# Tanh-based routing weights written by ScalarE, earlier softmax-sum reciprocals, and the fourth probability copy moved from VectorE to ScalarE

A Trainium2 kernel in raw Bass, reviewed for correctness before it was run.

## The reference

~~~python
import numpy as np
import jax
import jax.numpy as jnp
def _softmax(x, axis=-1):
    return jax.nn.softmax(x, axis=axis)
def _gelu(x):
    return jax.nn.gelu(x, approximate=True)
def _silu(x):
    return jax.nn.silu(x)
def _sigmoid(x):
    return jax.nn.sigmoid(x)
def _layernorm(x, axis=-1, eps=1e-05):
    m = jnp.mean(x, axis=axis, keepdims=True)
    v = jnp.var(x, axis=axis, keepdims=True)
    return (x - m) / jnp.sqrt(v + eps)
def _scatter_add(tgt, idx, src, axis=0):
    return tgt.at[idx].add(src)
def _segment_sum(src, seg, n):
    return jax.ops.segment_sum(src, seg, n)
kernel_name = 'mk_adj_ffn_d1_adj_r2_a7053f'
def setup_inputs(seed: int=0):
    np.random.seed(seed)
    _w = jnp.asarray
    def _rec_inputs():
        import jax
        import jax.numpy as jnp
        _gk = jax.random.key(seed)
        x = -0.0005207 + 1.001 * jax.random.normal(jax.random.fold_in(_gk, 1), (16, 512, 128), jnp.float32)
        _a = jax.random.bernoulli(jax.random.fold_in(_gk, 2), 0.0078125, (16, 512, 512))
        adj = _a.astype(jnp.int32)
        return (x, adj)
    x, adj = _rec_inputs()
    def _L0_gnn_setup():
        import jax, jax.numpy as jnp
        import numpy as np
        B, N, F_IN, F_OUT = (1, 4096, 128, 128)
        ALPHA = 0.2
        NEG_INF = -9000000000000000.0
        key = jax.random.key(seed)
        ks = jax.random.split(key, 8)
        feat = jax.random.normal(ks[0], (B, N, F_IN), dtype=jnp.float32)
        adj = jax.random.randint(ks[1], (B, N, N), 0, 2, dtype=jnp.int32)
        s = 1.414 * (6.0 / (F_IN + F_OUT)) ** 0.5
        W = jax.random.uniform(ks[2], (F_IN, F_OUT), minval=-s, maxval=s, dtype=jnp.float32)
        a_1 = jax.random.normal(ks[3], (F_OUT, 1), dtype=jnp.float32) * 0.1
        a_2 = jax.random.normal(ks[4], (F_OUT, 1), dtype=jnp.float32) * 0.1
        a_12 = jax.random.normal(ks[5], (F_OUT, F_OUT), dtype=jnp.float32) * (1.0 / F_OUT ** 0.5)
        W_1 = jax.random.uniform(ks[6], (F_IN, F_OUT), minval=-s, maxval=s, dtype=jnp.float32)
        W_2 = jax.random.uniform(ks[7], (F_IN, F_OUT), minval=-s, maxval=s, dtype=jnp.float32)
        return {'feat': feat, 'adj': adj, 'W': W, 'a_1': a_1, 'a_2': a_2, 'a_12': a_12, 'W_1': W_1, 'W_2': W_2}
    _L0_gnn_all = _L0_gnn_setup()
    _L0_gnn_in = {k: v for k, v in _L0_gnn_all.items() if k in ('W', 'a_1', 'a_2', 'a_12', 'W_1', 'W_2')}
    del _L0_gnn_all
    def _L0_ffn_setup():
        import jax, jax.numpy as jnp
        import numpy as np
        B, S, H, F, E, K = (8, 2048, 128, 256, 16, 2)
        EPS = 1e-05
        key = jax.random.key(seed)
        ks = jax.random.split(key, 9)
        sc = 0.02
        return {'x': jax.random.normal(ks[0], (B, S, H), dtype=jnp.float32), 'gate_w': jax.random.normal(ks[1], (H, E), dtype=jnp.float32) * sc, 'gate_b': jnp.zeros((E,), dtype=jnp.float32), 'w1': jax.random.normal(ks[2], (E, H, F), dtype=jnp.float32) * sc, 'b1': jnp.zeros((E, F), dtype=jnp.float32), 'w2': jax.random.normal(ks[3], (E, F, H), dtype=jnp.float32) * sc, 'b2': jnp.zeros((E, H), dtype=jnp.float32), 'gamma': jnp.ones((H,), dtype=jnp.float32), 'beta': jnp.zeros((H,), dtype=jnp.float32)}
    _L0_ffn_all = _L0_ffn_setup()
    _L0_ffn_in = {k: v for k, v in _L0_ffn_all.items() if k in ('gate_w', 'gate_b', 'w1', 'b1', 'w2', 'b2', 'gamma', 'beta')}
    del _L0_ffn_all
    return {'x': x, 'adj': adj, 'L0_gnn_W': _L0_gnn_in['W'], 'L0_gnn_a_1': _L0_gnn_in['a_1'], 'L0_gnn_a_2': _L0_gnn_in['a_2'], 'L0_gnn_a_12': _L0_gnn_in['a_12'], 'L0_gnn_W_1': _L0_gnn_in['W_1'], 'L0_gnn_W_2': _L0_gnn_in['W_2'], 'L0_ffn_gate_w': _L0_ffn_in['gate_w'], 'L0_ffn_gate_b': _L0_ffn_in['gate_b'], 'L0_ffn_w1': _L0_ffn_in['w1'], 'L0_ffn_b1': _L0_ffn_in['b1'], 'L0_ffn_w2': _L0_ffn_in['w2'], 'L0_ffn_b2': _L0_ffn_in['b2'], 'L0_ffn_gamma': _L0_ffn_in['gamma'], 'L0_ffn_beta': _L0_ffn_in['beta']}
def reference(x, adj, L0_gnn_W, L0_gnn_a_1, L0_gnn_a_2, L0_gnn_a_12, L0_gnn_W_1, L0_gnn_W_2, L0_ffn_gate_w, L0_ffn_gate_b, L0_ffn_w1, L0_ffn_b1, L0_ffn_w2, L0_ffn_b2, L0_ffn_gamma, L0_ffn_beta):
    import jax
    import jax.numpy as jnp
    def _L0_gnn_ref(feat, adj, W, a_1, a_2, a_12, W_1, W_2):
        import jax, jax.numpy as jnp
        import numpy as np
        B, N, F_IN, F_OUT = (1, 4096, 128, 128)
        ALPHA = 0.2
        NEG_INF = -9000000000000000.0
        h = jnp.matmul(feat, W)
        Ax = jnp.matmul(h, a_1)
        Ay = jnp.matmul(h, a_2)
        A_xy = jnp.matmul(jnp.matmul(h, a_12), jnp.swapaxes(h, 1, 2))
        logits = jnp.swapaxes(Ax, 1, 2) + Ay + A_xy
        e = jax.nn.leaky_relu(logits, negative_slope=ALPHA)
        e = jnp.where(adj > 0, e, NEG_INF)
        attention = jax.nn.softmax(e, axis=-1)
        h_prime = jnp.matmul(attention, feat)
        h_out = jnp.matmul(feat, W_1) + jnp.matmul(h_prime, W_2)
        return jax.nn.elu(h_out)
    def _L0_ffn_ref(x, gate_w, gate_b, w1, b1, w2, b2, gamma, beta):
        import jax, jax.numpy as jnp
        import numpy as np
        B, S, H, F, E, K = (8, 2048, 128, 256, 16, 2)
        EPS = 1e-05
        gate_logits = x @ gate_w + gate_b
        topk_vals, topk_idx = jax.lax.top_k(gate_logits, K)
        topk_w = jax.nn.softmax(topk_vals, axis=-1)
        h = jax.nn.relu(jnp.einsum('bsh,ehf->bsef', x, w1) + b1)
        expert_out = jnp.einsum('bsef,efh->bseh', h, w2) + b2
        sel = jnp.take_along_axis(expert_out, topk_idx[:, :, :, None], axis=2)
        moe = jnp.sum(topk_w[..., None] * sel, axis=2)
        y = x + moe
        mu = jnp.mean(y, axis=-1, keepdims=True)
        var = jnp.var(y, axis=-1, keepdims=True)
        return (y - mu) / jnp.sqrt(var + EPS) * gamma + beta
    x = x + _L0_gnn_ref(_layernorm(x, axis=-1), adj, L0_gnn_W, L0_gnn_a_1, L0_gnn_a_2, L0_gnn_a_12, L0_gnn_W_1, L0_gnn_W_2)
    x = x + _L0_ffn_ref(_layernorm(x, axis=-1), L0_ffn_gate_w, L0_ffn_gate_b, L0_ffn_w1, L0_ffn_b1, L0_ffn_w2, L0_ffn_b2, L0_ffn_gamma, L0_ffn_beta)
    return x
_drawn_inputs = setup_inputs
def setup_inputs(seed=0):
    import zlib
    import numpy as np
    out = dict(_drawn_inputs(seed))
    spreads = {'L0_ffn_gate_b': (0.0, 0.334),
     'L0_ffn_b1': (0.0, 0.8),
     'L0_ffn_b2': (0.0, 0.308),
     'L0_ffn_gamma': (1.0, 0.2),
     'L0_ffn_beta': (0.0, 0.1)}
    factors = {'L0_gnn_a_2': 5.115, 'L0_ffn_w1': 4.955, 'L0_ffn_w2': 3.901}
    for name, (base, spread) in spreads.items():
        noise = np.random.default_rng([zlib.crc32(name.encode()), seed]).standard_normal(out[name].shape)
        drawn = base * np.exp(spread * noise) if base else spread * noise
        out[name] = jnp.asarray(drawn.astype(out[name].dtype))
    for name, factor in factors.items():
        out[name] = (out[name] * factor).astype(out[name].dtype)
    return out
~~~

## The kernel before

This version passed the check below.

Parts that the change does not touch are left out, as marked.

~~~python
from contextlib import ExitStack
import concourse.bass as bass
from concourse import mybir
F32 = mybir.dt.float32
BF16 = mybir.dt.bfloat16
I32 = mybir.dt.int32
U32 = mybir.dt.uint32
ALU = mybir.AluOpType
ACT = mybir.ActivationFunctionType
AX_X = mybir.AxisListType.X
P = 128
ALPHA = 0.2
NEG_INF = -9e15
EPS = 1e-5
FAR = 1 << 20
def graph_attention_and_routed_experts(nc, x, adj, W, a_1, a_2, a_12, W_1, W_2, gate_w, gate_b, w1, b1, w2, b2,
                                       gamma, beta, out):
    G, N, D = x.shape
    TPG = N // P
    TILES = G * TPG
    TOK = G * N
    E, _, F = w1.shape
    FC = F // P
    K = 2
    assert D == P and N == 512 and FC == 2 and E == 16
    META = 2
    ROW = D + META
    BIN = TOK + P
    PAD_ROW = E * BIN
    TU = 16
    XS = 16
    WS = 12
    NB = 8
    XT = TOK * K // P + E
    XC = 2
    XB = 8
    XP = XT // XC
    assert XT % TU == 0
    TURNS = XT // TU
    assert 2 * (TURNS - 1) == G
    YB = 4
    OB = 4
    VB = 4
    RB = 4
    bins = nc.dram_tensor("expert_bins", (PAD_ROW + P, ROW), F32, kind="Internal").ap()
    results = nc.dram_tensor("expert_results", (TOK * K, D), F32, kind="Internal").ap()
    with ExitStack() as ctx:
        def sb(name, shape, dt=F32):
            return ctx.enter_context(nc.sbuf_tensor(name, shape, dt))
        def sem(name):
            return ctx.enter_context(nc.semaphore(name))
        bank = [ctx.enter_context(nc.psum_tensor(f"bank{i}", [P, 512], F32)) for i in range(8)]
# ... lines 53 to 58 left out
        tile_no = sb("tile_no", [P, XC])
        ones = sb("ones", [P, P])
        half = sb("half", [P, 2 * TPG])
        pad_rows = sb("pad_rows", [P, ROW])
# ... lines 63 to 66 left out
        WT = sb("WT", [P, D])
# ... lines 68 to 75 left out
        gate_bias = sb("gate_bias", [P, E])
        w2_sb = sb("w2_sb", [P, E * FC * D])
        b1_rows = sb("b1_rows", [E * FC, P])
        b1_cols = sb("b1_cols", [P, E * FC])
        b2_all = sb("b2_all", [P, E * D])
        gamma_all = sb("gamma_all", [P, D])
        beta_all = sb("beta_all", [P, D])
        x_sb = sb("x_sb", [P, TILES, D])
        token2 = sb("token2", [P, K, TILES], U32)
        row_min = sb("row_min", [P, TPG])
        row_sum = sb("row_sum", [P, TILES])
        gap = sb("gap", [P, TPG])
        gate_exp = sb("gate_exp", [P, TPG])
        gate_sum = sb("gate_sum", [P, TPG])
        with ExitStack() as graph_only:
            adj_sb = graph_only.enter_context(nc.sbuf_tensor("adj_sb", [P, TPG, N], I32))
            no_edge = graph_only.enter_context(nc.sbuf_tensor("no_edge", [P, TPG, N], BF16))
            relu4 = graph_only.enter_context(nc.sbuf_tensor("relu4", [P, 2, N], F32))
            prob = graph_only.enter_context(nc.sbuf_tensor("prob", [P, TPG, N], F32))
        yy = sb("yy", [P, YB, TPG, K * D])
        outn = sb("outn", [P, OB, TPG, D])
        feat = sb("feat", [P, TPG, D])
        featT = sb("featT", [P, 2, N])
        qT = sb("qT", [P, 2, N])
        vh = sb("vh", [P, 2, TPG, 2 * D])
        probT = sb("probT", [P, 2, N])
        z = sb("z", [P, TPG, D])
        z_exp = sb("z_exp", [P, TPG, D])
        rinv = sb("rinv", [P, TPG])
        bn = sb("bn", [P, 2 * TPG, 6])
        mv = sb("mv", [P, 2 * TPG, 2])
        var_eps = sb("var_eps", [P, 2 * TPG])
        rstd = sb("rstd", [P, 2 * TPG])
        feat_shift = sb("feat_shift", [P, TPG])
        row_out = sb("row_out", [P, RB, K, TPG, ROW])
        slots = sb("slots", [P, RB, TPG, K], U32)
        x2T = sb("x2T", [P, N])
        logit = sb("logit", [P, TPG, E])
# ... lines 114 to 124 left out
        PADC = 8
# ... lines 126 to 149 left out
        s_mv1, s_mv2 = sem("feat_variances_made"), sem("row_variances_made")
        s_rs1, s_rs2 = sem("feat_rstd_made"), sem("row_rstd_made")
        s_row_out, s_row_kept, s_slots = sem("row_out_copied"), sem("row_kept"), sem("slot_steps")
        s_pow = [sem("feat_rstd_step"), sem("row_rstd_step")]
        s_feat, s_x2n = sem("feat_made"), sem("rows_made")
        s_ft, s_ft_sb = sem("featT_done"), sem("featT_copied")
        s_qt, s_qt_sb = sem("qT_done"), sem("qT_copied")
        s_logit, s_fshift = sem("logits_done"), sem("feat_shift_made")
        s_hv, s_hv_sb = sem("vh_done"), sem("vh_copied")
        s_s, s_relu, s_em, s_exp = sem("scores_done"), sem("relu_made"), sem("masked_logits_made"), sem("prob_made")
        s_pt, s_pte, s_pto = sem("probT_done"), sem("probT_even_copied"), sem("probT_odd_copied")
        s_pv, s_z, s_e = sem("pv_done"), sem("z_made"), sem("elu_exp_made")
        s_zs = sem("z_steps")
        s_x2t, s_x2t_sb = sem("x2T_done"), sem("x2T_copied")
        s_gate = sem("gate_steps")
        s_member, s_rank, s_slot = sem("member_made"), sem("rank_done"), sem("slots_made")
        s_bin = [sem(f"rows_in_bins_{r}") for r in range(RB)]
        s_tab, s_tab_done, s_pad = sem("table_steps"), sem("table_made"), sem("padding_written")
        s_diag, s_spread = sem("table_diagonals_made"), sem("table_spread")
        s_padrow = sem("pad_tile_written")
        s_xg = [sem(f"tokens_loaded_{u}") for u in range(XS)]
        s_tx, s_xgt = sem("xgT_done"), sem("xgT_copied")
        s_mm1, s_hr = sem("hidden_done"), sem("hidden_relu_made")
        s_w1 = [sem(f"expert_w1_loaded_{u}") for u in range(WS)]
        s_mm2, s_y = sem("expert_out_done"), sem("expert_out_made")
        s_sc = [sem(f"results_scattered_{u}") for u in range(XS)]
        s_gap, s_gexp, s_biased = sem("gap_made"), sem("gate_exp_made"), sem("bias_added")
        s_yy = [sem(f"results_loaded_{u}") for u in range(YB)]
        s_fvar = sem("final_var_made")
        s_sum, s_fs, s_beta = sem("tokens_summed"), sem("final_stats"), sem("beta_added")
        s_shift = sem("final_shift_made")
        s_fg, s_fmv, s_frs, s_fn, s_fo = sem("gamma_used"), sem("final_var"), sem("final_rstd"), sem("final_normed"), sem("final_made")
        s_out = sem("out_stored")
        s_settled = {name: sem(f"waited_{name}") for name in ("Pool", "DVE")}
        def wait_for(eng, s, value):
            if not isinstance(value, int) or value > 0:
                eng.wait_ge(s, value)
        def settle(eng):
            eng.sem_inc(s_settled[eng.engine.name], 1)
        def tiles_of(array, k):
            return array[:, k * TPG:(k + 1) * TPG] if isinstance(k, int) else array[:, bass.ds(k * TPG, TPG)]
        def xg_of(k):
# ... lines 192 to 195 left out
        def tile_at(array, k, i):
            t = k * TPG + i
            return array[:, bass.ds(t, 1)] if not isinstance(t, int) else array[:, t:t + 1]
        class Steps:
            def __init__(self, eng, s, turn, each, done=0):
                self.eng, self.s, self.turn, self.each, self.n = eng, s, turn, each, done
            def did(self, ins):
                ins.then_inc(self.s, 1)
                self.n += 1
            def wait(self):
                self.eng.wait_ge(self.s, self.turn * self.each + self.n)
            def end(self):
# ... lines 208 to 238 left out
                    self.fetch(t // TU + 1)
        LAG = 3
        def xT_of(t):
            return bank[t % NB][:, 0:P]
        def hidden_of(t, c):
            return bank[t % NB][:, (1 + c) * P:(2 + c) * P]
        def out_psum(t):
            return bank[t % NB][:, 3 * P:3 * P + D]
        def free_registers(eng, regs):
            for r in regs:
                eng.free_register(r)
        LATE = 5
        GATE_STEPS, SLOT_STEPS = 3, 3
        def bin_wait(eng, g):
            if g >= 0:
                eng.wait_ge(s_bin[g % RB], 16 * K * TPG * (g // RB + 1))
        block = ctx.enter_context(nc.Block())
        @block.sync
        def _(sp):
            x_v = x.rearrange("g (i p) d -> g p i d", p=P)
            adj_v = adj.rearrange("g (i p) j -> g p i j", p=P)
            def bcast(v, n):
                return v.rearrange("(a n) -> a n", a=1).to_broadcast((P, n))
            def load_x(g):
                sp.dma_start(xg_of(g), x_v[g]).then_inc(s_x[g % 3], 16)
# ... lines 264 to 333 left out
        def _(pool):
# ... lines 335 to 357 left out
            def rstds(o, n, made, done):
                pool.wait_ge(made, n)
                settle(pool)
                nc.gpsimd.tensor_scalar(var_eps[:, o:o + TPG], mv[:, o:o + TPG, 1:2].rearrange("p a b -> p (a b)"), EPS,
                                        None, ALU.add).then_inc(s_pow[o // TPG], 1)
                pool.wait_ge(s_pow[o // TPG], n)
                if o == 0:
# ... lines 365 to 367 left out
            def scatter_row(g, i, j):
                r = g % RB
                nc.gpsimd.indirect_dma_start(bins, bass.IndirectOffsetOnAxis(ap=slots[:, r, i, j:j + 1], axis=0),
                                             row_out[:, r, j, i, :], None).then_inc(s_bin[r], 16)
            def after_masked(k, i):
                if has(k, 0):
                    pool.wait_ge(s_em, k * TPG + i + 1)
            def after_prob(k, n):
                if has(k, 0):
                    pool.wait_ge(s_exp, k * TPG + n)
            def body(k, b, h):
                if has(k, 4):
                    pool.wait_ge(s_slot, k - 3)
                    pool.wait_ge(s_row_out, k - 3)
                    settle(pool)
# ... lines 383 to 413 left out
            def gamma_product(g):
                pool.wait_ge(s_fn, g + 1)
                nc.gpsimd.tensor_tensor(outn[:, g % OB, :, :], outn[:, g % OB, :, :],
                                        gamma_all[:, :].rearrange("p (a d) -> p a d", a=1).to_broadcast((P, TPG, D)),
                                        ALU.mult).then_inc(s_fg, 1)
            pool.wait_ge(s_late, 16 * LATE)
            for g in range(G + 1):
# ... lines 421 to 427 left out
        def _(act):
# ... lines 429 to 441 left out
            copied(nc.scalar.copy(u2[:, :], bank[1][:, D + 1:D + 2]))
            def pt_copy(g, i):
                n = g * TPG + i
                act.wait_ge(s_pt, n + 1)
                wait_for(act, s_pv, n - 1)
                nc.scalar.copy(probT[:, i % 2, :], bank[2 + i % 2][:, :]).then_inc(s_pto if i % 2 else s_pte, 1)
            def relu(k, i):
                act.wait_ge(s_s, k * TPG + i + 1)
                nc.scalar.activation(relu4[:, i % 2, :], bank[i % 2][:, :], ACT.Relu, scale=4.0).then_inc(s_relu, 1)
            def exps(k, i):
                act.wait_ge(s_em, k * TPG + i + 1)
                nc.scalar.activation(prob[:, i, :], prob[:, i, :], ACT.Exp, bias=row_min[:, i:i + 1], scale=-1.0,
                                     accum_out=tile_at(row_sum, k, i)).then_inc(s_exp, 1)
            def elu_exp(g):
                act.wait_ge(s_z, g + 1)
                nc.scalar.activation(z_exp[:, :, :], z[:, :, :], ACT.Exp).then_inc(s_e, 1)
            def rows_copy(g):
                act.wait_ge(s_x2t, g + 1)
# ... lines 460 to 467 left out
            def features_copy(g, b):
                act.wait_ge(s_ft, g + 1)
                nc.scalar.activation(featT[:, b, :], bank[4][:, :], ACT.Identity, bias=ones[:, 0:1]).then_inc(s_ft_sb, 1)
            def queries_copy(g, b):
                act.wait_ge(s_qt, g + 1)
                if g == 0:
                    act.wait_ge(s_u1, 2)
                nc.scalar.activation(qT[:, b, :], bank[5][:, :], ACT.Identity, bias=u1[:, :]).then_inc(s_qt_sb, 1)
            def rows_out(g):
                act.wait_ge(s_x2n, g + 1)
                nc.scalar.copy(row_out[:, g % RB, 1, :, 0:D], row_out[:, g % RB, 0, :, 0:D]).then_inc(s_row_out, 1)
            def features(g):
                act.wait_ge(s_fshift, g + 1)
                wait_for(act, s_ft, g)
                for c in range(TPG):
                    last = nc.scalar.activation(feat[:, c, :], x_sb[:, g * TPG + c, :], ACT.Identity,
                                                bias=feat_shift[:, c:c + 1], scale=rstd[:, c:c + 1])
                last.then_inc(s_feat, 1)
            def gate_exps(g):
                act.wait_ge(s_gap, g + 1)
                wait_for(act, s_slot, g)
                nc.scalar.activation(gate_exp[:, :], gap[:, :], ACT.Exp).then_inc(s_gexp, 1)
            def body(k, b, h):
                if has(k, 0):
                    relu(k, 0)
                if has(k, 1):
                    pt_copy(k - 1, 0)
                if has(k, 0):
                    relu(k, 1)
                    exps(k, 0)
                if has(k, 3):
                    rows_copy(k - 3)
                if has(k, 1):
                    pt_copy(k - 1, 1)
                if has(k, 0):
                    products_copy(k, b)
                if has(k, 1):
                    pt_copy(k - 1, 2)
                if has(k, 2):
                    elu_exp(k - 2)
                if has(k, 0):
                    exps(k, 1)
                    relu(k, 2)
                if k == 0:
                    features(1)
                if has(k, -1):
                    features_copy(k + 1, 1 - b)
                if has(k, 3):
                    rows_out(k - 3)
                    gate_exps(k - 3)
                if has(k, 0):
                    relu(k, 3)
                    exps(k, 3)
                if has(k, -1):
                    queries_copy(k + 1, 1 - b)
                if has(k, 0):
                    exps(k, 2)
                if has(k, -2) and k != -1:
                    features(k + 2)
            turns(body)
            act.wait_ge(s_tab, 1)
            at, regs = int_registers(act, base_i, E // 2, E // 2, PAD_ROW)
            for e in range(E // 2):
                act.dma_start(bins[bass.ds(at[e], P), :], pad_rows[:, :]).then_inc(s_pad, 16)
            free_registers(act, regs)
# ... lines 533 to 540 left out
            def hidden_relu(t):
# ... lines 542 to 544 left out
                for c in range(FC):
                    r = nc.scalar.activation(hidT[:, t % NB, c * P:(c + 1) * P], hidden_of(t, c), ACT.Relu,
                                             bias=b1_cols[:, bass.ds(e * FC + c, 1)])
                r.then_inc(s_hr, 1)
            for step in range(XT + LAG):
# ... lines 550 to 554 left out
            def normalise(g):
                act.wait_ge(s_shift, g + 1)
                wait_for(act, s_fo, g - OB + 1)
                for i in range(TPG):
                    r = nc.scalar.activation(outn[:, g % OB, i, :], bank[4 + g % 4][:, i * P:(i + 1) * P], ACT.Identity,
                                             bias=shift[:, g % VB, i:i + 1], scale=final_rstd[:, g % VB, i:i + 1])
                r.then_inc(s_fn, 1)
            for g in range(G):
                normalise(g)
        @block.tensor
        def _(pe):
# ... lines 566 to 578 left out
            pe.wait_ge(s_wt_sb, 5)
            mm(bank[1][:, 2 * D:2 * D + 1], ones[:, :], u1[:, :], start=True, stop=True).then_inc(s_wt, 1)
            pe.wait_ge(s_M, 3)
            mm(bank[0][:, 0:1], M_sb[:, :], ones[:, 0:1], start=True, stop=True).then_inc(s_wt, 1)
            def prob_transposes(g, i):
                pe.wait_ge(s_exp, g * TPG + i + 1)
                wait_for(pe, s_pto if i % 2 else s_pte, g * 2 + i // 2)
                for c in range(TPG):
                    last = nc.tensor.transpose(bank[2 + i % 2][:, c * P:(c + 1) * P], prob[:, i, c * P:(c + 1) * P],
                                               ident[:, :])
                last.then_inc(s_pt, 1)
            def scores(k, b, i):
                if i == 0:
# ... lines 592 to 596 left out
            def values(g, b, i):
                if i == 0:
                    wait_for(pe, s_z, g)
                    pe.wait_ge(s_hv_sb, 2 * g + 2)
                pe.wait_ge(s_pto if i % 2 else s_pte, g * 2 + i // 2 + 1)
                for c in range(TPG):
                    last = mm(bank[6][:, i * P:(i + 1) * P], probT[:, i % 2, c * P:(c + 1) * P], vh[:, b, c, 0:D],
                              start=(c == 0), stop=(c == TPG - 1))
                last.then_inc(s_pv, 1)
            def ranks(g):
                pe.wait_ge(s_member, g + 1)
# ... lines 608 to 624 left out
            def rows_transposes(g):
                pe.wait_ge(s_x2n, g + 1)
                wait_for(pe, s_slot, g)
                for c in range(TPG):
                    last = nc.tensor.transpose(bank[7][:, c * P:(c + 1) * P], row_out[:, g % RB, 0, c, 0:D], ident[:, :])
# ... lines 630 to 692 left out
            def x_transpose(t):
                pe.wait_ge(s_xg[t % XS], 16 * (t // XS + 1))
                wait_for(pe, s_biased, t - NB + 1)
                nc.tensor.transpose(xT_of(t), xg[:, t % XS, 0:D], ident[:, :]).then_inc(s_tx, 1)
            def first(t):
# ... lines 698 to 709 left out
            for step in range(XT + 2 * LAG):
# ... lines 711 to 715 left out
                if step < XT:
                    x_transpose(step)
            pe.wait_ge(s_biased, XT)
            for g in range(G):
                pe.wait_ge(s_yy[g % YB], 16 * (g // YB + 1))
# ... lines 721 to 726 left out
        def _(dve):
            V = nc.vector
# ... lines 729 to 731 left out
            def mask(k):
                dve.wait_ge(s_adj, 16 * (k + 1))
                wait_for(dve, s_s, k * TPG)
                V.tensor_scalar(no_edge[:, :, :], adj_sb[:, :, :], 0.0, NEG_INF, ALU.is_le, ALU.mult).then_inc(s_mask, 1)
            def stats(k, o, s_stats, s_made):
                settle(dve)
# ... lines 738 to 741 left out
                settle(dve)
                for i in range(TPG):
                    last = V.bn_aggr(mv[:, o + i, :], bn[:, o + i, :])
                last.then_inc(s_made, 1)
            V.memset(mv[:, :, :], 1.0).then_inc(s_bn, 1)
            dve.wait_ge(s_bn, 1)
            def scores(k, i):
                dve.wait_ge(s_relu, k * TPG + i + 1)
                wait_for(dve, s_pt, (k - 1) * TPG + i + 1)
                settle(dve)
                V.tensor_tensor_reduce(prob[:, i, :], bank[i % 2][:, :], relu4[:, i % 2, :], -ALPHA, 3e38,
                                       ALU.add, ALU.min, row_min[:, i:i + 1]).then_inc(s_em, 1)
            def pt_copy(g, i):
                n = g * TPG + i
                dve.wait_ge(s_pt, n + 1)
                wait_for(dve, s_pv, n - 1)
                V.tensor_copy(probT[:, i % 2, :], bank[2 + i % 2][:, :]).then_inc(s_pto, 1)
            def elu_parts(g, b):
                zs = Steps(dve, s_zs, g, 3)
                dve.wait_ge(s_pv, (g + 1) * TPG)
                zs.did(V.reciprocal(rinv[:, :], tiles_of(row_sum, g)))
                zs.wait()
                for i in range(TPG):
                    last = V.scalar_tensor_tensor(out=z[:, i, :], in0=bank[6][:, i * P:(i + 1) * P],
                                                  scalar=rinv[:, i:i + 1], in1=vh[:, b, i, D:2 * D], op0=ALU.mult,
                                                  op1=ALU.add)
                last.then_inc(s_z, 1)
            def elu_sum(g):
                zs = Steps(dve, s_zs, g, 3, 1)
                dve.wait_ge(s_z, g + 1)
                zs.did(V.scalar_tensor_tensor(out=xg_of(g), in0=z[:, :, :], scalar=0.0, in1=xg_of(g),
                                              op0=ALU.max, op1=ALU.add))
                dve.wait_ge(s_e, g + 1)
                zs.wait()
                zs.did(V.scalar_tensor_tensor(out=xg_of(g), in0=z_exp[:, :, :], scalar=1.0, in1=xg_of(g),
                                              op0=ALU.min, op1=ALU.add))
                zs.wait()
                zs.end()
            def feature_shift(g):
                dve.wait_ge(s_rs1, g + 1)
                wait_for(dve, s_feat, g)
                V.scalar_tensor_tensor(out=feat_shift[:, :], in0=mv[:, 0:TPG, 0:1].rearrange("p a b -> p (a b)"), scalar=-1.0,
                                       in1=rstd[:, 0:TPG], op0=ALU.mult, op1=ALU.mult).then_inc(s_fshift, 1)
            def rows(g):
                dve.wait_ge(s_rs2, g + 1)
                bin_wait(dve, g - RB)
                for i in range(TPG):
                    last = V.tensor_scalar(row_out[:, g % RB, 0, i, 0:D], xt(g, i), mv[:, TPG + i, 0:1],
                                           rstd[:, TPG + i:TPG + i + 1], ALU.subtract, ALU.mult)
                last.then_inc(s_x2n, 1)
            def query_weights():
                dve.wait_ge(s_wt_sb, 5)
                dve.wait_ge(s_wt, 3)
                V.tensor_reduce(M_rows[:, 0:1], bank[2][:, 0:D], AX_X, ALU.add).then_inc(s_M, 1)
                dve.wait_ge(s_M, 1)
                V.tensor_scalar(M_rows[:, 1:2], M_rows[:, 0:1], u2[:, 0:1], -1.0 / D, ALU.subtract, ALU.mult).then_inc(s_M, 1)
                dve.wait_ge(s_M, 2)
                V.tensor_scalar(M_sb[:, :], bank[2][:, 0:D], M_rows[:, 1:2], None, ALU.add).then_inc(s_M, 1)
            def query_bias():
                dve.wait_ge(s_wt, 4)
                V.scalar_tensor_tensor(out=u1[:, :], in0=bank[1][:, 2 * D:2 * D + 1], scalar=-1.0 / D, in1=u1[:, :],
                                       op0=ALU.mult, op1=ALU.add).then_inc(s_u1, 1)
                V.scalar_tensor_tensor(out=W21[:, :], in0=bank[3][:, 0:2 * D], scalar=-1.0 / D, in1=W21[:, :],
                                       op0=ALU.mult, op1=ALU.add).then_inc(s_W21, 1)
                dve.wait_ge(s_wt, 5)
                dve.wait_ge(s_u1, 1)
# ... lines 808 to 811 left out
            def body(k, b, h):
                if k == -2:
                    first_stats(0)
                    query_weights()
                    feature_shift(0)
                    query_bias()
                    return
                if k == -1:
                    mask(0)
                    first_stats(1)
                    return
                if has(k, 0):
                    scores(k, 0)
                if has(k, 2):
                    elu_parts(k - 2, b)
                if has(k, 0):
                    scores(k, 1)
                if k == 0:
                    feature_shift(1)
                if has(k, -2):
                    first_stats(k + 2)
                if has(k, 3):
                    gate(k - 3)
                if has(k, 2):
                    elu_sum(k - 2)
                    stats(k - 2, TPG, s_bn2, s_mv2)
                if has(k, 0):
                    scores(k, 2)
                    scores(k, 3)
                if has(k, 1):
                    pt_copy(k - 1, 3)
                if has(k, 3):
                    slot(k - 3)
                if has(k, -2):
                    feature_shift(k + 2)
                if has(k, -1):
                    mask(k + 1)
                if has(k, 2):
                    rows(k - 2)
            def gate(g):
                s = Steps(dve, s_gate, g, GATE_STEPS)
                dve.wait_ge(s_logit, g + 1)
                if g == 0:
                    dve.wait_ge(s_gate_w, 16 * 2)
                s.did(V.tensor_tensor(logit[:, :, :], bank[7][:, E:E + TPG * E].rearrange("p (a e) -> p a e", a=TPG),
                                      gate_bias[:, :].rearrange("p (a e) -> p a e", a=1).to_broadcast((P, TPG, E)), ALU.add))
                s.wait()
                settle(dve)
                for i in range(TPG):
                    last = V.max(top[:, i, :], logit[:, i, :])
                s.did(last)
                s.wait()
                settle(dve)
                for i in range(TPG):
                    V.max_index(top_no[:, i, :], top[:, i, :], logit[:, i, :])
                wait_for(dve, s_gexp, g)
                V.tensor_tensor(gap[:, :], top[:, :, 1:2].rearrange("p a b -> p (a b)"),
                                top[:, :, 0:1].rearrange("p a b -> p (a b)"), ALU.subtract).then_inc(s_gap, 1)
                dve.wait_ge(s_gap, g + 1)
                s.did(V.tensor_tensor(onehot[:, :, :].rearrange("p (a k) e -> p a k e", k=K),
                                      expert_no[:, :].rearrange("p (a k e) -> p a k e", a=1, k=1).to_broadcast((P, TPG, K, E)),
                                      top_no[:, :, 0:K].rearrange("p a (k e) -> p a k e", e=1).to_broadcast((P, TPG, K, E)),
                                      ALU.is_equal))
                s.wait()
                oh = onehot[:, :, :].rearrange("p (a k) e -> p a k e", k=K)
                V.tensor_tensor(member[:, :, :], oh[:, :, 0, :], oh[:, :, 1, :], ALU.add).then_inc(s_member, 1)
                s.end()
            def slot(g):
                s, r = Steps(dve, s_slots, g, SLOT_STEPS), g % RB
                dve.wait_ge(s_rank, g + 1)
                s.did(V.tensor_tensor(place[:, :, :], bank[7][:, E:(TPG + 1) * E].rearrange("p (a e) -> p a e", a=TPG),
                                      base[:, :].rearrange("p (a e) -> p a e", a=1).to_broadcast((P, TPG, E)), ALU.add))
                dve.wait_ge(s_gexp, g + 1)
                V.tensor_scalar(gate_sum[:, :], gate_exp[:, :], 1.0 / K, 1.0 / K, ALU.mult, ALU.add)
                V.tensor_copy(row_out[:, r, :, :, D:D + 1].rearrange("p j a b -> p j (a b)").bitcast(U32),
                              token2[:, :, g * TPG:(g + 1) * TPG])
                s.wait()
                V.tensor_tensor(picked[:, :, :].rearrange("p (a k) e -> p a k e", k=K),
                                onehot[:, :, :].rearrange("p (a k) e -> p a k e", k=K),
                                place[:, :, :].rearrange("p a (k e) -> p a k e", k=1).to_broadcast((P, TPG, K, E)), ALU.mult)
                s.did(V.tensor_tensor(base[:, :], base[:, :], bank[7][:, (TPG + 1) * E:(TPG + 2) * E], ALU.add))
                s.wait()
                s.did(V.reciprocal(row_out[:, r, 0, :, D + 1:D + 2].rearrange("p a b -> p (a b)"), gate_sum[:, :]))
                s.wait()
                V.tensor_tensor(row_out[:, r, 1, :, D + 1:D + 2].rearrange("p a b -> p (a b)"), gate_exp[:, :],
                                row_out[:, r, 0, :, D + 1:D + 2].rearrange("p a b -> p (a b)"), ALU.mult)
                with nc.allow_low_precision(reason="summed in float32; row numbers are whole"):
                    V.tensor_reduce(slots[:, r, :, :].rearrange("p a k -> p (a k)"), picked[:, :, :], AX_X,
                                    ALU.add).then_inc(s_slot, 1)
                s.end()
            dve.wait_ge(s_const, 1)
            turns(body)
            tb = Steps(dve, s_tab, 0, 999)
            dve.wait_ge(s_b1, 1)
            V.tensor_copy(b1_cols[:, :], bank[1][:, 0:E * FC]).then_inc(s_b1_cols, 1)
            dve.wait_ge(s_slots, G * SLOT_STEPS)
            tb.did(V.tensor_copy(base_i[:, :], base[:, :]))
            tb.did(V.tensor_tensor(cnt[:, :], base[:, :], bin_start[:, :], ALU.subtract))
            tb.wait()
            tb.did(V.tensor_scalar(cnt_i[:, :], cnt[:, :], float(P - 1), None, ALU.add))
            tb.did(V.memset(scan[0][:, :], 0.0))
            tb.did(V.memset(scan[1][:, :], 0.0))
            tb.wait()
            tb.did(V.tensor_scalar(ntile_i[:, :], cnt_i[:, :], 7, None, ALU.logical_shift_right))
            tb.wait()
            tb.did(V.tensor_copy(scan[0][:, PADC:], ntile_i[:, :]))
            for n, by in enumerate((1, 2, 4, 8)):
                tb.wait()
                a, b = scan[n % 2], scan[1 - n % 2]
                tb.did(V.tensor_tensor(b[:, PADC:], a[:, PADC:], a[:, PADC - by:PADC + E - by], ALU.add))
            tb.wait()
            ends = scan[0][:, PADC:].rearrange("p (a e) -> p a e", a=1).to_broadcast((P, XC, E))
            tb.did(V.tensor_tensor(passed[:, :, :], ends,
                                   tile_no[:, :].rearrange("p (a e) -> p a e", e=1).to_broadcast((P, XC, E)), ALU.is_le))
            tb.wait()
            tb.did(V.tensor_reduce(col[:, 0, :], passed[:, :, :], AX_X, ALU.add))
            tb.did(V.tensor_tensor(passed_ends[:, :, :], passed[:, :, :], ends, ALU.mult))
            tb.wait()
            tb.did(V.tensor_reduce(col[:, 1, :], passed_ends[:, :, :], AX_X, ALU.max))
            tb.did(V.tensor_scalar(col[:, 3, :], col[:, 0, :], float(E - 1), None, ALU.min))
            tb.wait()
            tb.did(V.tensor_tensor(col[:, 1, :], tile_no[:, :], col[:, 1, :], ALU.subtract))
            tb.did(V.tensor_scalar(col[:, 2, :], col[:, 0, :], float(BIN), None, ALU.mult))
            tb.wait()
            tb.did(V.scalar_tensor_tensor(out=col[:, 2, :], in0=col[:, 1, :], scalar=float(P), in1=col[:, 2, :],
                                          op0=ALU.mult, op1=ALU.add))
            tb.wait()
            for j in range(2):
                for c in range(XC):
                    last = V.tensor_scalar(diag[0:XP, j, c * XP:(c + 1) * XP], ident[0:XP, 0:XP], col[0:XP, 2 + j, c:c + 1],
                                           None, ALU.mult)
            last.then_inc(s_diag, 1)
            dve.wait_ge(s_spread, 1)
            tb.did(V.tensor_copy(expert_i[:, :], bank[0][:, XT:2 * XT]))
            V.tensor_scalar(first_row_i[:, :], bank[0][:, 0:XT], float(PAD_ROW), None, ALU.min).then_inc(s_tab_done, 1)
            dve.wait_ge(s_late, 16 * LATE)
            dve.wait_ge(s_tab_done, 1)
            experts = TileNumbers(dve, expert_i, E - 1)
            def out_of(t):
                e, v = experts.of(t), t % XS
                dve.wait_ge(s_mm2, t + 1)
                wait_for(dve, s_sc[v], 16 * (t // XS))
                V.tensor_tensor(y[:, v, :], out_psum(t), b2_all[:, bass.ds(e * D, D)], ALU.add).then_inc(s_biased, 1)
                dve.wait_ge(s_biased, t + 1)
                V.scalar_tensor_tensor(out=y[:, v, :], in0=y[:, v, :], scalar=xg[:, v, D + 1:D + 2], in1=xg[:, v, 0:D],
                                       op0=ALU.mult, op1=ALU.add).then_inc(s_y, 1)
            def add_beta(g):
                V.scalar_tensor_tensor(out=xg_of(g), in0=xg_of(g), scalar=-1.0,
                                       in1=beta_all[:, :].rearrange("p (a d) -> p a d", a=1).to_broadcast((P, TPG, D)),
                                       op0=ALU.add, op1=ALU.add).then_inc(s_beta, 1)
            for t in range(XT):
                out_of(t)
# ... lines 964 to 971 left out
            def final_shift(g):
                dve.wait_ge(s_frs, g + 1)
                V.scalar_tensor_tensor(out=shift[:, g % VB, :], in0=final_mv[:, g % VB, :, 0:1].rearrange("p a b -> p (a b)"),
                                       scalar=-1.0, in1=final_rstd[:, g % VB, :], op0=ALU.mult,
                                       op1=ALU.mult).then_inc(s_shift, 1)
            def final_variance(g):
                dve.wait_ge(s_fs, g + 1)
# ... lines 979 to 982 left out
                V.tensor_scalar(final_var[:, g % VB, :], final_mv[:, g % VB, :, 1:2].rearrange("p a b -> p (a b)"), K * K * EPS,
                                None, ALU.add).then_inc(s_fvar, 1)
            def final_sum(g):
                dve.wait_ge(s_fg, g + 1)
                V.tensor_tensor(xg_of(g), outn[:, g % OB, :, :], xg_of(g), ALU.add).then_inc(s_fo, 1)
            dve.wait_ge(s_beta, G)
            for g in range(G + 3):
# ... lines 990 to 997 left out
_INS = ["x", "adj", "L0_gnn_W", "L0_gnn_a_1", "L0_gnn_a_2", "L0_gnn_a_12", "L0_gnn_W_1", "L0_gnn_W_2", "L0_ffn_gate_w",
        "L0_ffn_gate_b", "L0_ffn_w1", "L0_ffn_b1", "L0_ffn_w2", "L0_ffn_b2", "L0_ffn_gamma", "L0_ffn_beta"]
def kernel(**inputs):
# ... lines 1001 to 1006 left out
    for name in _INS:
        a = _np.ascontiguousarray(inputs[name])
        arrays[f"in_{name}_dram"] = a
        args.append(nc.dram_tensor(f"in_{name}_dram", a.shape, _mybir.dt.from_np(a.dtype), kind="ExternalInput").ap())
    out = nc.dram_tensor("out_0_dram", arrays["in_x_dram"].shape, _mybir.dt.float32, kind="ExternalOutput").ap()
# ... lines 1012 to 1015 left out
~~~

## The change

The change takes work off VectorE in the graph turn. Routing weights become 1 ± tanh(-gap/2), which ScalarE writes straight into `row_out`, so the exp, sum, reciprocal and product chain in `slot` goes away. The row-sum reciprocal moves one turn ahead, to run as soon as all four `exps` are done, so `elu_parts` can start when the value matmuls finish. The last `probT` copy joins the other three on ScalarE.

~~~diff
--- before.py
+++ after.py
@@ -84,10 +84,9 @@
         token2 = sb("token2", [P, K, TILES], U32)
         row_min = sb("row_min", [P, TPG])
         row_sum = sb("row_sum", [P, TILES])
         gap = sb("gap", [P, TPG])
-        gate_exp = sb("gate_exp", [P, TPG])
-        gate_sum = sb("gate_sum", [P, TPG])
+        gate_tanh = sb("gate_tanh", [P, TPG])
         with ExitStack() as graph_only:
             adj_sb = graph_only.enter_context(nc.sbuf_tensor("adj_sb", [P, TPG, N], I32))
             no_edge = graph_only.enter_context(nc.sbuf_tensor("no_edge", [P, TPG, N], BF16))
             relu4 = graph_only.enter_context(nc.sbuf_tensor("relu4", [P, 2, N], F32))
@@ -158,9 +157,9 @@
         s_hv, s_hv_sb = sem("vh_done"), sem("vh_copied")
         s_s, s_relu, s_em, s_exp = sem("scores_done"), sem("relu_made"), sem("masked_logits_made"), sem("prob_made")
         s_pt, s_pte, s_pto = sem("probT_done"), sem("probT_even_copied"), sem("probT_odd_copied")
         s_pv, s_z, s_e = sem("pv_done"), sem("z_made"), sem("elu_exp_made")
-        s_zs = sem("z_steps")
+        s_zs, s_rinv = sem("z_steps"), sem("row_sums_inverted")
         s_x2t, s_x2t_sb = sem("x2T_done"), sem("x2T_copied")
         s_gate = sem("gate_steps")
         s_member, s_rank, s_slot = sem("member_made"), sem("rank_done"), sem("slots_made")
         s_bin = [sem(f"rows_in_bins_{r}") for r in range(RB)]
@@ -172,9 +171,9 @@
         s_mm1, s_hr = sem("hidden_done"), sem("hidden_relu_made")
         s_w1 = [sem(f"expert_w1_loaded_{u}") for u in range(WS)]
         s_mm2, s_y = sem("expert_out_done"), sem("expert_out_made")
         s_sc = [sem(f"results_scattered_{u}") for u in range(XS)]
-        s_gap, s_gexp, s_biased = sem("gap_made"), sem("gate_exp_made"), sem("bias_added")
+        s_gap, s_gtanh, s_biased = sem("gap_made"), sem("gate_tanh_made"), sem("bias_added")
         s_yy = [sem(f"results_loaded_{u}") for u in range(YB)]
         s_fvar = sem("final_var_made")
         s_sum, s_fs, s_beta = sem("tokens_summed"), sem("final_stats"), sem("beta_added")
         s_shift = sem("final_shift_made")
@@ -247,9 +246,9 @@
         def free_registers(eng, regs):
             for r in regs:
                 eng.free_register(r)
         LATE = 5
-        GATE_STEPS, SLOT_STEPS = 3, 3
+        GATE_STEPS, SLOT_STEPS = 3, 2
         def bin_wait(eng, g):
             if g >= 0:
                 eng.wait_ge(s_bin[g % RB], 16 * K * TPG * (g // RB + 1))
         block = ctx.enter_context(nc.Block())
@@ -482,12 +481,15 @@
                 for c in range(TPG):
                     last = nc.scalar.activation(feat[:, c, :], x_sb[:, g * TPG + c, :], ACT.Identity,
                                                 bias=feat_shift[:, c:c + 1], scale=rstd[:, c:c + 1])
                 last.then_inc(s_feat, 1)
-            def gate_exps(g):
+            def gate_weights(g):
                 act.wait_ge(s_gap, g + 1)
-                wait_for(act, s_slot, g)
-                nc.scalar.activation(gate_exp[:, :], gap[:, :], ACT.Exp).then_inc(s_gexp, 1)
+                nc.scalar.activation(gate_tanh[:, :], gap[:, :], ACT.Tanh, scale=-0.5).then_inc(s_gtanh, 1)
+                act.wait_ge(s_gtanh, g + 1)
+                for j in range(K):
+                    nc.scalar.activation(row_out[:, g % RB, j, :, D + 1:D + 2].rearrange("p a b -> p (a b)"), gate_tanh[:, :],
+                                         ACT.Identity, bias=ones[:, 0:1], scale=1.0 - 2.0 * j)
             def body(k, b, h):
                 if has(k, 0):
                     relu(k, 0)
                 if has(k, 1):
@@ -512,12 +514,15 @@
                     features(1)
                 if has(k, -1):
                     features_copy(k + 1, 1 - b)
                 if has(k, 3):
+                    gate_weights(k - 3)
                     rows_out(k - 3)
-                    gate_exps(k - 3)
                 if has(k, 0):
                     relu(k, 3)
+                if has(k, 1):
+                    pt_copy(k - 1, 3)
+                if has(k, 0):
                     exps(k, 3)
                 if has(k, -1):
                     queries_copy(k + 1, 1 - b)
                 if has(k, 0):
@@ -750,25 +755,21 @@
                 wait_for(dve, s_pt, (k - 1) * TPG + i + 1)
                 settle(dve)
                 V.tensor_tensor_reduce(prob[:, i, :], bank[i % 2][:, :], relu4[:, i % 2, :], -ALPHA, 3e38,
                                        ALU.add, ALU.min, row_min[:, i:i + 1]).then_inc(s_em, 1)
-            def pt_copy(g, i):
-                n = g * TPG + i
-                dve.wait_ge(s_pt, n + 1)
-                wait_for(dve, s_pv, n - 1)
-                V.tensor_copy(probT[:, i % 2, :], bank[2 + i % 2][:, :]).then_inc(s_pto, 1)
+            def inverse_sums(g):
+                dve.wait_ge(s_exp, (g + 1) * TPG)
+                V.reciprocal(rinv[:, :], tiles_of(row_sum, g)).then_inc(s_rinv, 1)
             def elu_parts(g, b):
-                zs = Steps(dve, s_zs, g, 3)
+                dve.wait_ge(s_rinv, g + 1)
                 dve.wait_ge(s_pv, (g + 1) * TPG)
-                zs.did(V.reciprocal(rinv[:, :], tiles_of(row_sum, g)))
-                zs.wait()
                 for i in range(TPG):
                     last = V.scalar_tensor_tensor(out=z[:, i, :], in0=bank[6][:, i * P:(i + 1) * P],
                                                   scalar=rinv[:, i:i + 1], in1=vh[:, b, i, D:2 * D], op0=ALU.mult,
                                                   op1=ALU.add)
                 last.then_inc(s_z, 1)
             def elu_sum(g):
-                zs = Steps(dve, s_zs, g, 3, 1)
+                zs = Steps(dve, s_zs, g, 2)
                 dve.wait_ge(s_z, g + 1)
                 zs.did(V.scalar_tensor_tensor(out=xg_of(g), in0=z[:, :, :], scalar=0.0, in1=xg_of(g),
                                               op0=ALU.max, op1=ALU.add))
                 dve.wait_ge(s_e, g + 1)
@@ -823,8 +824,10 @@
                 if has(k, 0):
                     scores(k, 0)
                 if has(k, 2):
                     elu_parts(k - 2, b)
+                if has(k, 1):
+                    inverse_sums(k - 1)
                 if has(k, 0):
                     scores(k, 1)
                 if k == 0:
                     feature_shift(1)
@@ -837,10 +840,8 @@
                     stats(k - 2, TPG, s_bn2, s_mv2)
                 if has(k, 0):
                     scores(k, 2)
                     scores(k, 3)
-                if has(k, 1):
-                    pt_copy(k - 1, 3)
                 if has(k, 3):
                     slot(k - 3)
                 if has(k, -2):
                     feature_shift(k + 2)
@@ -863,9 +864,9 @@
                 s.wait()
                 settle(dve)
                 for i in range(TPG):
                     V.max_index(top_no[:, i, :], top[:, i, :], logit[:, i, :])
-                wait_for(dve, s_gexp, g)
+                wait_for(dve, s_gtanh, g)
                 V.tensor_tensor(gap[:, :], top[:, :, 1:2].rearrange("p a b -> p (a b)"),
                                 top[:, :, 0:1].rearrange("p a b -> p (a b)"), ALU.subtract).then_inc(s_gap, 1)
                 dve.wait_ge(s_gap, g + 1)
                 s.did(V.tensor_tensor(onehot[:, :, :].rearrange("p (a k) e -> p a k e", k=K),
@@ -880,22 +881,16 @@
                 s, r = Steps(dve, s_slots, g, SLOT_STEPS), g % RB
                 dve.wait_ge(s_rank, g + 1)
                 s.did(V.tensor_tensor(place[:, :, :], bank[7][:, E:(TPG + 1) * E].rearrange("p (a e) -> p a e", a=TPG),
                                       base[:, :].rearrange("p (a e) -> p a e", a=1).to_broadcast((P, TPG, E)), ALU.add))
-                dve.wait_ge(s_gexp, g + 1)
-                V.tensor_scalar(gate_sum[:, :], gate_exp[:, :], 1.0 / K, 1.0 / K, ALU.mult, ALU.add)
                 V.tensor_copy(row_out[:, r, :, :, D:D + 1].rearrange("p j a b -> p j (a b)").bitcast(U32),
                               token2[:, :, g * TPG:(g + 1) * TPG])
                 s.wait()
                 V.tensor_tensor(picked[:, :, :].rearrange("p (a k) e -> p a k e", k=K),
                                 onehot[:, :, :].rearrange("p (a k) e -> p a k e", k=K),
                                 place[:, :, :].rearrange("p a (k e) -> p a k e", k=1).to_broadcast((P, TPG, K, E)), ALU.mult)
                 s.did(V.tensor_tensor(base[:, :], base[:, :], bank[7][:, (TPG + 1) * E:(TPG + 2) * E], ALU.add))
                 s.wait()
-                s.did(V.reciprocal(row_out[:, r, 0, :, D + 1:D + 2].rearrange("p a b -> p (a b)"), gate_sum[:, :]))
-                s.wait()
-                V.tensor_tensor(row_out[:, r, 1, :, D + 1:D + 2].rearrange("p a b -> p (a b)"), gate_exp[:, :],
-                                row_out[:, r, 0, :, D + 1:D + 2].rearrange("p a b -> p (a b)"), ALU.mult)
                 with nc.allow_low_precision(reason="summed in float32; row numbers are whole"):
                     V.tensor_reduce(slots[:, r, :, :].rearrange("p a k -> p (a k)"), picked[:, :, :], AX_X,
                                     ALU.add).then_inc(s_slot, 1)
                 s.end()
~~~

## The check

The check is the build for the chip, then a run in the instruction-level simulator with its race detector on. The run must end, and the outputs must be finite and agree with the reference within bounds. The ways it can end:

A. it passes
B. a data race: two accesses to the same memory (SBUF, PSUM or DRAM) that nothing orders, a PSUM bank conflict among them
C. a semaphore race: a wait that different increments can meet, or an increment or clear that is not ordered with a wait and can change what the wait sees
D. deadlock or hang: instructions wait on each other for ever, whether the build finds the cycle, the simulator stops, or the run times out
E. NaN or inf turns up in an output or on the way
F. wrong values: finite, but they differ from the reference by more than the check allows
G. a read of memory that was never written or still holds another tile's data, or an access out of bounds
H. the build refuses the kernel: no space, an operand or instruction that the hardware rules do not allow, or a check of the builder such as low-precision accumulation
I. the chip stops the program with an error

## The review, before the run

**Routing algebra.** The old weights were 2/(1+e^gap) and e^gap times that. The new ones are 1+tanh(-gap/2) and 1-tanh(-gap/2), which are identical. `scale=1.0 - 2.0 * j` gives +1 and -1, with `ones` as bias. The factor K, which `K * K * EPS` relies on, is kept. Cancellation in the small weight is about 1e-7 absolute, which is harmless.

**`row_out` weight column.**
- The earlier scatter of this slot is closed by `bin_wait(dve, g - RB)` in `rows(g)`. VectorE runs `gate(g)` after it, and ScalarE waits `s_gap >= g + 1`.
- Pool waits `s_row_out` and `s_slot`. `gate_weights` now precedes `rows_out` on ScalarE, so `s_row_out` covers the weights.
- Dropping the `s_gexp` wait from `slot` leaves VectorE's token write (column D) unordered with ScalarE's writes (column D+1, and 0:D of j=1) in the drain turns. The bytes are disjoint, so this matters only to a detector that compares bounding spans.

**`gap` and `gate_tanh`.** `wait_for(dve, s_gtanh, g)` protects `gap`. The Tanh-to-Identity read is guarded by `act.wait_ge(s_gtanh, g + 1)`. The next Tanh overwrites `gate_tanh` after the Identities. In full turns the relu → `s_em` → exps chain orders the two. Between the last two drain turns the `rows_copy` → `s_x2t_sb` → `s_logit` → `s_gap` chain does.

**`rinv`.**
- Read-after-write is closed by `s_rinv >= g + 1`.
- `row_sum` is closed by `s_exp >= (g+1)*TPG`. All four increments are needed, so the 0, 1, 3, 2 order of `exps` does not matter.
- In turn k, `elu_parts(k-2)` reads `rinv` and `inverse_sums(k-1)` overwrites it straight after, with no wait on `s_z`. This is a write after a read on one in-order engine. The Trainium skill's VectorE page describes stale same-engine results for a read after a write, and this is the other direction. A strict detector could still object, so this place deserves the least trust.

**`probT` and bank 3.** ScalarE's `pt_copy(g, 3)` waits `s_pt >= 4g+4` and `s_pv >= 4g+2`, so `values(g,1)` has finished with `probT[:, 1]`. It increments `s_pto`, which now has a single producer. PE's waits `g*2 + i//2` and `+1` still match two odd copies per graph.

**Deadlock.**
- The old VectorE copy came after `scores(k,3)`, hence after `relu(k,3)` and `gate(k-3)`. The new place needs a subset of that.
- `exps(k,3)` already depended on `s_pt` for (k-1,3) through `scores(k,3)`. The new burden is `s_pv` for (k-1,1), which needs only the early `pt_copy(k-1,1)` and PE order. Nothing visible makes PE wait on ScalarE's later work before that value product.
- `inverse_sums(k-1)` follows `scores(k,0)`, which needs `relu(k,0)`. ScalarE issues that after `exps(k-1,2)`, so the wait adds no cycle.
- Drain: `inverse_sums(G-1)` runs at k=G and `elu_parts(G-1)` at k=G+1. `pt_copy(G-1,3)` is outside the `has(k,0)` guard, so it still runs at k=G.

**Counts.** `slot` now increments `s_slots` twice (`place`, `base`), matching `SLOT_STEPS = 2` and the final `G * SLOT_STEPS`. The reduce of `picked` is still behind `s.wait()` after `base`. `elu_sum` makes two `s_zs` steps with `each=2` and no offset. A hidden hard-coded 3 would break this, but none is visible.

**Build.** The rearranged strided output is the view the old reciprocal used. Identity with a pointer bias is already used here. The Trainium skill's ScalarE page lists tanh in the same table set as exp. One more semaphore and slightly less SBUF are no concern.

Chances: A 67%, B 18%, C 2%, D 6%, E 1%, F 3%, G 1%, H 2%, I 0%.

Forecast: A

## The result

The version failed with a data race.

~~~text
RaceCondition: Single-core race (core 0)
WRITE(rinv) without proper synchronization with prior op READ(rinv) which is DVE instruction #66, but this WRITE is only synchronized with DVE instructions through #63.
Prior Instruction I-13796 : DVE TensorScalarPtr wait:S[pv_done]>=4 out=[dt.float32@z_set:[[512, 128], [1, 128]]] in=[dt.float32@bank6_set:[[512, 128], [1, 128]], dt.float32@rinv_set:[[4, 128], [1, 1]], dt.float32@vh_set+128:[[2048, 128], [1, 128]]] op0=AluOpType.mult reverse0=False op1=AluOpType.add reverse1=False apply_transpose=False is_tensor_scalar_addr=False is_scalar_tensor_tensor=True is_tensor_tensor_scan=False negate_second_output=False 
Current Instruction I-13801 : DVE Reciprocal wait:S[prob_made]>=8 out=[dt.float32@rinv_set:[[4, 128], [1, 4]]] in=[dt.float32@row_sum_set+4:[[64, 128], [1, 4]]]  update:S[row_sums_inverted]++1
~~~

## The repair

A later version passed the same check. Against the failing version:

~~~diff
--- before.py
+++ after.py
@@ -819,31 +819,31 @@
                     return
                 if k == -1:
                     mask(0)
                     first_stats(1)
                     return
                 if has(k, 0):
                     scores(k, 0)
                 if has(k, 2):
                     elu_parts(k - 2, b)
-                if has(k, 1):
-                    inverse_sums(k - 1)
                 if has(k, 0):
                     scores(k, 1)
                 if k == 0:
                     feature_shift(1)
                 if has(k, -2):
                     first_stats(k + 2)
                 if has(k, 3):
                     gate(k - 3)
                 if has(k, 2):
                     elu_sum(k - 2)
                     stats(k - 2, TPG, s_bn2, s_mv2)
+                if has(k, 1):
+                    inverse_sums(k - 1)
                 if has(k, 0):
                     scores(k, 2)
                     scores(k, 3)
                 if has(k, 3):
                     slot(k - 3)
                 if has(k, -2):
                     feature_shift(k + 2)
                 if has(k, -1):
                     mask(k + 1)
~~~

## Which parts matter

Each of these was run through the same check:

- only the part of the repair at lines 828 to 829 (from `if has(k, 1):`) of the failing version: deadlocked ("DeadlockException: Deadlock detected! / simulate(): machine quiescent with 7 timeline(s) still parked — deadlock: /   core 0 I-13793: parked on SemWait { wait: SyncWait { sync_type: semaphore, id: 151, ant_name: Some("row_sums_inverted"), wait_mode: sem_ge_imm, wait_value: Some(1), wait_reg: None }, receive_overhead_ns: 11 }")
- only the part of the repair at lines 841 to 841 (from `if has(k, 0):`) of the failing version: failed with a data race, as before

## Why

**The fault.** `rinv` has a single buffer. VectorE reads the values of one graph from it and then overwrites them with the values of the next graph. Nothing between the two makes VectorE wait for the reads to complete.

In turn k the failing version issues these on VectorE, in this order:

- `elu_parts(k - 2, b)`: four `V.scalar_tensor_tensor` with `scalar=rinv[:, i:i + 1]`. The completion of the last one is signalled by `last.then_inc(s_z, 1)`.
- `inverse_sums(k - 1)`: `dve.wait_ge(s_exp, (g + 1) * TPG)`, then `V.reciprocal(rinv[:, :], tiles_of(row_sum, g))`.

**The message, counted out.** The current instruction waits `prob_made` >= 8. `(g + 1) * TPG` = 8 gives g = 1, and `row_sum_set+4` is `tiles_of(row_sum, 1)`. So this is `inverse_sums(1)`, called at k = 2.

The prior instruction waits `pv_done` >= 4. `(g + 1) * TPG` = 4 gives g = 0, so it belongs to `elu_parts(0)` in the same turn. Its `rinv_set` and `z_set` operands have no offset, so it is the i = 0 product.

**Why the wait on `s_exp` does not help.** That semaphore is incremented by ScalarE's `exps` of graph 1. Those depend on `s_em` from `scores(1, i)`, which VectorE issued in turn k = 1, before `elu_parts(0)`. That chain can therefore vouch only for VectorE instructions older than the reads. The tool says the same: the write is synchronized through #63 and the read is #66. The detector does not accept VectorE's program order as ordering.

**Why the old version passed.** Its reciprocal stood at the head of `elu_parts`. The reads of graph g were followed in the same turn by `elu_sum(g)` with `dve.wait_ge(s_z, g + 1)`, and the next reciprocal came a turn later. Moving the reciprocal forward carried it across that wait.

**The repair.** It is a pure move of `inverse_sums(k - 1)` to after `elu_sum(k - 2)` and `stats(...)`. At k = 2, VectorE now waits `s_z` >= 1 inside `elu_sum(0)`, after the last product of `elu_parts(0)`, and only then writes `rinv`. At k = 1 no earlier reader exists. This is a real order built on a completion semaphore, so it cures the race under the detector's rule. The wait in `elu_sum` is enough by itself. Standing after `stats` as well is not needed to order `rinv`.

**The parts.** With the early call removed and no later one added, no producer of `s_rinv` is left. The waiter is `dve.wait_ge(s_rinv, g + 1)` in `elu_parts(0)`. The only increment is in `inverse_sums`, which nothing calls, so it parks on `row_sums_inverted` at 1. With only the later call added, the early one remains and the race is reported as before. Both halves are needed, as one move.

Adding `wait_for(dve, s_z, g)` at the start of `inverse_sums`, in the early place, should also order the pair (not run).

**Not settled.** Which instruction #63 is cannot be read from the message. The repaired version keeps the tanh weights, the moved fourth copy and the new step counts, and it passes, so none of them is the cause.

## On a chip

Nothing shown demonstrates harm on a chip: the Trainium skill's VectorE page reports stale data for a same-engine read after a write, while this is a write after a read on the same engine. If the reciprocal did land early, rows of one graph would be scaled by the next graph's sums, with no error raised. So the check's objection is certain and damage on silicon is open.

## The review in hindsight

The review found the exact pair. It wrote that `inverse_sums(k-1)` "overwrites it straight after, with no wait on `s_z`", and called it the place that "deserves the least trust". It still forecast A, with 18% on B.

The step that went wrong was the weight put on "This is a write after a read on one in-order engine", which is true in itself. That was treated as near enough to ordering, on a skill page's silence about this direction. But the check includes a race detector, and the review itself noted that a strict detector could object.

The code gave a firmer test. In the version that passed, `elu_sum(g)` held `dve.wait_ge(s_z, g + 1)` between the reads of `rinv` and the next reciprocal. The diff put the reciprocal ahead of that wait. Tracing the one wait left, `s_exp` of graph k-1, leads back to `scores` of the turn before, older than the reads. With no path through any semaphore, the suspicion was open and should have decided the letter.

The other worry about a detector, disjoint columns of `row_out`, did not come true: the repaired version keeps those writes and passes.

## What to carry to other kernels

When an instruction is moved earlier, list the waits it crosses and ask which buffer reuse each one was ordering, including reuse within one engine. This race detector reported an overwrite of a buffer that the same engine had just read, so follow a completion semaphore from the last reader to the new writer and do not rely on queue order. A wait on another engine counts only if its chain leads back to instructions at or after those readers.
